# Layer-norm path rewritten in place on the Vector engine, with adapter-weight splitting and the prologue schedule rearranged

A Trainium2 kernel in raw Bass, reviewed for correctness before it was run.

## The reference

~~~python
import numpy as np
import jax
import jax.numpy as jnp
def _softmax(x, axis=-1):
    return jax.nn.softmax(x, axis=axis)
def _gelu(x):
    return jax.nn.gelu(x, approximate=True)
def _silu(x):
    return jax.nn.silu(x)
def _sigmoid(x):
    return jax.nn.sigmoid(x)
def _layernorm(x, axis=-1, eps=1e-05):
    m = jnp.mean(x, axis=axis, keepdims=True)
    v = jnp.var(x, axis=axis, keepdims=True)
    return (x - m) / jnp.sqrt(v + eps)
def _scatter_add(tgt, idx, src, axis=0):
    return tgt.at[idx].add(src)
def _segment_sum(src, seg, n):
    return jax.ops.segment_sum(src, seg, n)
kernel_name = 'mk_cond_resid_d2_seqx_r2_c74ad0'
def setup_inputs(seed: int=0):
    np.random.seed(seed)
    _w = jnp.asarray
    def _rec_inputs():
        import jax
        import jax.numpy as jnp
        _rk = jax.random.key(seed)
        x = -7.109e-05 + 0.9999 * jax.random.normal(jax.random.fold_in(_rk, 1), (16, 512, 512), jnp.float32)
        _lenS = 512 - jax.random.randint(jax.random.fold_in(_rk, 7), (16,), 0, max(1, 512 // 4) + 1, jnp.int32)
        _lenS2 = 512 - jax.random.randint(jax.random.fold_in(_rk, 8), (16,), 0, max(1, 512 // 4) + 1, jnp.int32)
        itok_B_0_8 = jax.random.randint(jax.random.fold_in(_rk, 11), (16,), 0, 9, jnp.int32)
        itok_B_0_7 = jax.random.randint(jax.random.fold_in(_rk, 12), (16,), 0, 8, jnp.int32)
        return (x, itok_B_0_8, itok_B_0_7)
    x, itok_B_0_8, itok_B_0_7 = _rec_inputs()
    def _L0_cond_setup():
        import jax, jax.numpy as jnp
        import numpy as np
        LN_EPS = 1e-05
        key = jax.random.key(seed)
        ks = jax.random.split(key, 8)
        B, S, H, A, L = (32, 1024, 512, 128, 10)
        return {'hidden_states': jax.random.normal(ks[0], (B, S, H), dtype=jnp.float32), 'language_ids': jax.random.randint(ks[1], (B,), 0, L, dtype=jnp.int64), 'W1': jax.random.normal(ks[2], (L, H, A), dtype=jnp.float32) * (1.0 / np.sqrt(H)), 'b1': jnp.zeros((L, A), dtype=jnp.float32), 'W2': jax.random.normal(ks[3], (L, A, H), dtype=jnp.float32) * (1.0 / np.sqrt(A)), 'b2': jnp.zeros((L, H), dtype=jnp.float32), 'gamma': jnp.ones((L, H), dtype=jnp.float32), 'beta': jnp.zeros((L, H), dtype=jnp.float32)}
    _L0_cond_all = _L0_cond_setup()
    _L0_cond_in = {k: v for k, v in _L0_cond_all.items() if k in ('W1', 'b1', 'W2', 'b2', 'gamma', 'beta')}
    del _L0_cond_all
    def _L1_cond_setup():
        import jax, jax.numpy as jnp
        import numpy as np
        IN, HID, OUT, PART, E = (512, 2048, 512, 128, 8)
        B, N = (16, 1024)
        key = jax.random.key(seed)
        ks = jax.random.split(key, 8)
        s1 = 1.0 / np.sqrt(IN)
        s2 = 1.0 / np.sqrt(HID)
        return {'x': jax.random.normal(ks[0], (B, N, IN), dtype=jnp.float32), 'indices': jax.random.randint(ks[1], (B,), 0, E, dtype=jnp.int64), 'W1': jax.random.uniform(ks[2], (IN, HID), jnp.float32, -s1, s1), 'b1': jax.random.uniform(ks[3], (HID,), jnp.float32, -s1, s1), 'W2': jax.random.uniform(ks[4], (HID, OUT - PART), jnp.float32, -s2, s2), 'b2': jax.random.uniform(ks[5], (OUT - PART,), jnp.float32, -s2, s2), 'We': jax.random.uniform(ks[6], (E, HID, PART), jnp.float32, -s2, s2), 'be': jax.random.uniform(ks[7], (E, PART), jnp.float32, -s2, s2)}
    _L1_cond_all = _L1_cond_setup()
    _L1_cond_in = {k: v for k, v in _L1_cond_all.items() if k in ('W1', 'b1', 'W2', 'b2', 'We', 'be')}
    del _L1_cond_all
    return {'x': x, 'itok_B_0_8': itok_B_0_8, 'itok_B_0_7': itok_B_0_7, 'L0_cond_W1': _L0_cond_in['W1'], 'L0_cond_b1': _L0_cond_in['b1'], 'L0_cond_W2': _L0_cond_in['W2'], 'L0_cond_b2': _L0_cond_in['b2'], 'L0_cond_gamma': _L0_cond_in['gamma'], 'L0_cond_beta': _L0_cond_in['beta'], 'L1_cond_W1': _L1_cond_in['W1'], 'L1_cond_b1': _L1_cond_in['b1'], 'L1_cond_W2': _L1_cond_in['W2'], 'L1_cond_b2': _L1_cond_in['b2'], 'L1_cond_We': _L1_cond_in['We'], 'L1_cond_be': _L1_cond_in['be']}
def reference(x, itok_B_0_8, itok_B_0_7, L0_cond_W1, L0_cond_b1, L0_cond_W2, L0_cond_b2, L0_cond_gamma, L0_cond_beta, L1_cond_W1, L1_cond_b1, L1_cond_W2, L1_cond_b2, L1_cond_We, L1_cond_be):
    import jax
    import jax.numpy as jnp
    def _L0_cond_ref(hidden_states, language_ids, W1, b1, W2, b2, gamma, beta):
        import jax, jax.numpy as jnp
        import numpy as np
        LN_EPS = 1e-05
        w1 = W1[language_ids]
        w2 = W2[language_ids]
        h = jnp.einsum('bsh,bha->bsa', hidden_states, w1) + b1[language_ids][:, None, :]
        h = jax.nn.relu(h)
        adapted = jnp.einsum('bsa,bah->bsh', h, w2) + b2[language_ids][:, None, :]
        x = hidden_states + adapted
        mean = jnp.mean(x, axis=-1, keepdims=True)
        var = jnp.mean(jnp.square(x - mean), axis=-1, keepdims=True)
        normed = (x - mean) * jax.lax.rsqrt(var + LN_EPS)
        return normed * gamma[language_ids][:, None, :] + beta[language_ids][:, None, :]
    def _L1_cond_ref(x, indices, W1, b1, W2, b2, We, be):
        import jax, jax.numpy as jnp
        import numpy as np
        IN, HID, OUT, PART, E = (512, 2048, 512, 128, 8)
        B, N = (16, 1024)
        h = jax.nn.gelu(jnp.einsum('bni,ih->bnh', x, W1) + b1, approximate=False)
        shared_x = jnp.einsum('bnh,ho->bno', h, W2) + b2
        We_sel = We[indices]
        be_sel = be[indices]
        expert_x = jnp.einsum('bnh,bhp->bnp', h, We_sel) + be_sel[:, None, :]
        return jnp.concatenate([shared_x, expert_x], axis=-1)
    x = x + _L0_cond_ref(x, itok_B_0_8, L0_cond_W1, L0_cond_b1, L0_cond_W2, L0_cond_b2, L0_cond_gamma, L0_cond_beta)
    x = x + _L1_cond_ref(x, itok_B_0_7, L1_cond_W1, L1_cond_b1, L1_cond_W2, L1_cond_b2, L1_cond_We, L1_cond_be)
    return x
_drawn_inputs = setup_inputs
def setup_inputs(seed=0):
    import zlib
    import numpy as np
    out = dict(_drawn_inputs(seed))
    spreads = {'L0_cond_b1': (0.0, 0.1),
     'L0_cond_b2': (0.0, 0.1),
     'L0_cond_gamma': (1.0, 0.2),
     'L0_cond_beta': (0.0, 0.1)}
    factors = {'L1_cond_b1': 8.0, 'L1_cond_b2': 8.0, 'L1_cond_be': 8.0}
    for name, (base, spread) in spreads.items():
        noise = np.random.default_rng([zlib.crc32(name.encode()), seed]).standard_normal(out[name].shape)
        drawn = base * np.exp(spread * noise) if base else spread * noise
        out[name] = jnp.asarray(drawn.astype(out[name].dtype))
    for name, factor in factors.items():
        out[name] = (out[name] * factor).astype(out[name].dtype)
    return out
~~~

## The kernel before

This version passed the check below.

~~~python
import numpy as np
import concourse.bass as bass
from concourse import mybir
P = 128
class Batch:
    def __init__(self, reg, offset):
        self.reg, self.offset = reg, offset
    def index(self):
        return self.reg + self.offset
    def count(self, per_batch, extra):
        return self.reg * per_batch + (self.offset * per_batch + extra)
def build(nc, xT, x, lang, expert, a_w1, a_b1, a_w2, a_b2, a_gamma, a_beta,
          m_w1, m_b1, m_w2, m_b2, m_we, m_be, out):
    f32, f32r, i32 = mybir.dt.float32, mybir.dt.float32r, mybir.dt.int32
    ALU, ACT = mybir.AluOpType, mybir.ActivationFunctionType
    EPS = 1e-5
    BATCHES, TOK, D = x.shape
    HID = m_b1.shape[0] * m_b1.shape[1]
    SHARED, PART = m_w2.shape[1], m_we.shape[-1]
    LANGS, EXPERTS = a_w1.shape[0], m_we.shape[0]
    KC = D // P
    TT = TOK // P
    HC = HID // P
    LAG = 2
    PAIRS = HC // 2
    def sb(name, shape, dt=f32):
        return nc.alloc_sbuf_tensor(name, shape, dt)
    w1_hi, w1_lo = (sb(f"w1_{h}", [P, HC, KC, P], f32r) for h in ("hi", "lo"))
    w2_hi, w2_lo = (sb(f"w2_{h}", [P, HC, D], f32r) for h in ("hi", "lo"))
    x1T_hi, x1T_lo = (sb(f"x1T_{h}", [P, KC, TOK], f32r) for h in ("hi", "lo"))
    g_raw = sb("g_raw", [P, 2, TOK])
    g_hi, g_lo = (sb(f"g_{h}", [P, 2, TOK], f32r) for h in ("hi", "lo"))
    x1 = sb("x1", [P, TT, D])
    resid = sb("resid", [P, TT, D])
    expert_raw = sb("expert_raw", [P, 2, 2, PART])
    m_bias = sb("m_bias", [P, D])
    m_b1_sb = sb("m_b1_sb", [P, HC])
    xT_raw = sb("xT_raw", [P, 2, TOK])
    xT_hi, xT_lo = (sb(f"xT_{h}", [P, 2, TOK], f32r) for h in ("hi", "lo"))
    x_sb = sb("x_sb", [P, TT, D])
    u = sb("u", [P, 2, D])
    a_w_raw = sb("a_w_raw", [P, 2, D])
    aw1_hi, aw1_lo = (sb(f"aw1_{h}", [P, KC, P], f32r) for h in ("hi", "lo"))
    aw2_hi, aw2_lo = (sb(f"aw2_{h}", [P, D], f32r) for h in ("hi", "lo"))
    h0_raw = xT_raw[:, 0, :]
    h0_hi, h0_lo = (sb(f"h0_{h}", [P, TOK], f32r) for h in ("hi", "lo"))
    b2_bc, gamma_bc, beta_bc = (sb(n, [P, D]) for n in ("b2_bc", "gamma_bc", "beta_bc"))
    a_b1_sb = sb("a_b1_sb", [P, 1])
    stats = sb("stats", [P, 6])
    mean_var = sb("mean_var", [P, 2, 2])
    var_eps = sb("var_eps", [P, 2])
    rstd = sb("rstd", [P, 2])
    spare = sb("spare", [P, 1])
    ones = sb("ones", [P, 1, 1])
    minus_half = sb("minus_half", [P, 1])
    ident = sb("ident", [P, P])
    w_raw = resid
    up = [nc.alloc_psum_tensor(f"up{n}", [P, TOK], f32) for n in range(2)]
    down = [nc.alloc_psum_tensor(f"down{t}", [P, D], f32) for t in range(TT)]
    aux = [nc.alloc_psum_tensor(f"aux{n}", [P, TOK], f32) for n in range(2)]
    def sem(name):
        return nc.alloc_semaphore(name)
    in_xT = [sem(f"in_xT{n}") for n in range(2)]
    in_x = [sem(f"in_x{t}") for t in range(TT)]
    in_aw = [sem(f"in_aw{n}") for n in range(2)]
    in_vec, in_b1, in_mb, in_const = sem("in_vec"), sem("in_b1"), sem("in_mb"), sem("in_const")
    in_e = [sem(f"in_e{n}") for n in range(2)]
    in_w = [sem(f"in_w{n}") for n in range(4)]
    out_done = [sem(f"out_done{t}") for t in range(TT)]
    pe_up, pe_down, pe_y = sem("pe_up"), sem("pe_down"), sem("pe_y")
    pe_a1, pe_a2, pe_tr = sem("pe_a1"), sem("pe_a2"), sem("pe_tr")
    act_g, act_ghi, act_xhi = sem("act_g"), sem("act_ghi"), sem("act_xhi")
    act_h0, act_h0hi, act_x1hi = sem("act_h0"), sem("act_h0hi"), sem("act_x1hi")
    dve_glo, dve_xlo, dve_h0lo, dve_x1lo = sem("dve_glo"), sem("dve_xlo"), sem("dve_h0lo"), sem("dve_x1lo")
    dve_u, dve_st, dve_mv, dve_var, dve_nrm, dve_out = (
        sem(n) for n in ("dve_u", "dve_st", "dve_mv", "dve_var", "dve_nrm", "dve_out"))
    pool_c, pool_ident, pool_aw, pool_awh = sem("pool_c"), sem("pool_ident"), sem("pool_aw"), sem("pool_awh")
    pool_xb, pool_rstd, pool_gm, pool_x1, pool_res = (
        sem(n) for n in ("pool_xb", "pool_rstd", "pool_gm", "pool_x1", "pool_res"))
    pool_eh, pool_e = sem("pool_eh"), sem("pool_e")
    act_whi, dve_w = sem("act_whi"), sem("dve_w")
    def raw(ap):
        return ap.bitcast(f32)
    def three_passes(eng, bank, a_hi, a_lo, b_hi, b_lo, first, last):
        eng.matmul(bank, a_hi, b_hi, start=first, stop=False)
        eng.matmul(bank, a_hi, b_lo, start=False, stop=False)
        return eng.matmul(bank, a_lo, b_hi, start=False, stop=last)
    def pe_up_step(eng, i, j):
        if j >= 2:
            eng.wait_ge(act_g, i.count(HC, j - 1))
        eng.wait_ge(dve_w, 2 * j + 1)
        for k in range(KC):
            if j == 0:
                eng.wait_ge(dve_x1lo, i.count(KC, k + 1))
            last = three_passes(eng, up[j % 2][:, :], w1_hi[:, j, k, :], w1_lo[:, j, k, :],
                                x1T_hi[:, k, :], x1T_lo[:, k, :], k == 0, k == KC - 1)
        last.then_inc(pe_up, 1)
    def pe_down_step(eng, i, j):
        if j == 0:
            eng.wait_ge(dve_out, i.count(TT, 0))
        eng.wait_ge(dve_w, 2 * j + 2)
        if j % 2 == 0:
            eng.wait_ge(pool_e, i.count(PAIRS, j // 2 + 1))
        eng.wait_ge(dve_glo, i.count(HC, j + 1))
        for t in range(TT):
            s = slice(t * P, (t + 1) * P)
            last = three_passes(eng, down[t][:, :], g_hi[:, j % 2, s], g_lo[:, j % 2, s],
                                w2_hi[:, j, :], w2_lo[:, j, :], j == 0, j == HC - 1)
            if j == HC - 1:
                last.then_inc(pe_y, 1)
            elif t == TT - 1:
                last.then_inc(pe_down, 1)
    def pe_adapter_up(eng, m, k):
        if k == 0:
            eng.wait_ge(pool_aw, m.count(2, 1))
        eng.wait_ge(dve_xlo, m.count(KC, k + 1))
        three_passes(eng, aux[0][:, :], aw1_hi[:, k, :], aw1_lo[:, k, :], xT_hi[:, k % 2, :],
                     xT_lo[:, k % 2, :], k == 0, k == KC - 1).then_inc(pe_a1, 1)
    def pe_adapter_down(eng, m, t):
        if t == 0:
            eng.wait_ge(pool_aw, m.count(2, 2))
            eng.wait_ge(dve_h0lo, m.count(1, 1))
        if t >= 2:
            eng.wait_ge(dve_u, m.count(TT, t - 1))
        s = slice(t * P, (t + 1) * P)
        three_passes(eng, aux[(t + 1) % 2][:, :], h0_hi[:, s], h0_lo[:, s],
                     aw2_hi[:, :], aw2_lo[:, :], True, True).then_inc(pe_a2, 1)
    def pe_transpose(eng, m, c):
        if c == 0:
            eng.wait_ge(pool_x1, m.count(TT, TT))
        if c >= 2:
            eng.wait_ge(dve_x1lo, m.count(KC, c - 1))
        for t in range(TT):
            last = eng.transpose(aux[(c + 1) % 2][:, t * P:(t + 1) * P],
                                 x1[:, t, c * P:(c + 1) * P], ident[:, :])
        last.then_inc(pe_tr, 1)
    def act_gelu(eng, i, j):
        eng.wait_ge(pe_up, i.count(HC, j + 1))
        eng.wait_ge(dve_glo, i.count(HC, max(j - 1, 0)))
        eng.activation(g_raw[:, j % 2, :], up[j % 2][:, :], ACT.Gelu,
                       bias=m_b1_sb[:, j:j + 1]).then_inc(act_g, 1)
    def act_gelu_hi(eng, i, j):
        eng.wait_ge(act_g, i.count(HC, j + 1))
        if j >= 2:
            eng.wait_ge(pe_down, i.count(HC - 1, j - 1))
        else:
            eng.wait_ge(pe_y, i.count(TT, 0))
        eng.copy(g_hi[:, j % 2, :], g_raw[:, j % 2, :]).then_inc(act_ghi, 1)
    def weight_tiles(j, n):
        slot = (2 * j + n) % 4
        if n == 0:
            return (w_raw[:, slot, :],
                    *(w[:, j, :, :].rearrange("p k n -> p (k n)") for w in (w1_hi, w1_lo)))
        return (w_raw[:, slot, 0:SHARED], w2_hi[:, j, 0:SHARED], w2_lo[:, j, 0:SHARED])
    def act_weights_hi(eng, j):
        for n in range(2):
            src, hi, _ = weight_tiles(j, n)
            eng.wait_ge(in_w[(2 * j + n) % 4], 16 * ((2 * j + n) // 4 + 1))
            eng.copy(hi, src).then_inc(act_whi, 1)
    def act_xT_hi(eng, m, k):
        eng.wait_ge(in_xT[k % 2], m.count(16 * KC // 2, 16 * (k // 2 + 1)))
        eng.wait_ge(pe_a1, m.count(KC, max(k - 1, 0)))
        eng.copy(xT_hi[:, k % 2, :], xT_raw[:, k % 2, :]).then_inc(act_xhi, 1)
    def act_relu(eng, m):
        eng.wait_ge(pe_a1, m.count(KC, KC))
        eng.wait_ge(dve_xlo, m.count(KC, KC))
        eng.wait_ge(in_b1, m.count(16, 16))
        eng.activation(h0_raw, aux[0][:, :], ACT.Relu, bias=a_b1_sb[:, 0:1]).then_inc(act_h0, 1)
        eng.wait_ge(act_h0, m.count(1, 1))
        eng.wait_ge(pe_a2, m.count(TT, 0))
        eng.copy(h0_hi[:, :], h0_raw).then_inc(act_h0hi, 1)
    def act_x1T_hi(eng, m, c):
        eng.wait_ge(pe_tr, m.count(KC, c + 1))
        eng.wait_ge(pe_up, m.count(HC, 0))
        eng.copy(x1T_hi[:, c, :], aux[(c + 1) % 2][:, :]).then_inc(act_x1hi, 1)
    def dve_gelu_lo(eng, i, j):
        eng.wait_ge(act_ghi, i.count(HC, j + 1))
        eng.tensor_tensor(g_lo[:, j % 2, :], g_raw[:, j % 2, :], raw(g_hi[:, j % 2, :]),
                          ALU.subtract).then_inc(dve_glo, 1)
    def dve_weights_lo(eng, j):
        for n in range(2):
            src, hi, lo = weight_tiles(j, n)
            eng.wait_ge(act_whi, 2 * j + n + 1)
            eng.tensor_tensor(lo, src, raw(hi), ALU.subtract).then_inc(dve_w, 1)
    def dve_xT_lo(eng, m, k):
        eng.wait_ge(act_xhi, m.count(KC, k + 1))
        eng.tensor_tensor(xT_lo[:, k % 2, :], xT_raw[:, k % 2, :], raw(xT_hi[:, k % 2, :]),
                          ALU.subtract).then_inc(dve_xlo, 1)
    def dve_relu_lo(eng, m):
        eng.wait_ge(act_h0hi, m.count(1, 1))
        eng.tensor_tensor(h0_lo[:, :], h0_raw, raw(h0_hi[:, :]), ALU.subtract).then_inc(dve_h0lo, 1)
    def dve_x1T_lo(eng, m, c):
        eng.wait_ge(act_x1hi, m.count(KC, c + 1))
        eng.tensor_tensor(x1T_lo[:, c, :], aux[(c + 1) % 2][:, :], raw(x1T_hi[:, c, :]),
                          ALU.subtract).then_inc(dve_x1lo, 1)
    def dve_moments(eng, m, t):
        s = t % 2
        eng.wait_ge(pe_a2, m.count(TT, t + 1))
        eng.wait_ge(pool_xb, m.count(2 * TT, 2 * t + 1))
        eng.tensor_tensor(u[:, s, :], aux[(t + 1) % 2][:, :], u[:, s, :], ALU.add).then_inc(dve_u, 1)
        eng.wait_ge(dve_u, m.count(TT, t + 1))
        eng.bn_stats(stats[:, :], u[:, s, :]).then_inc(dve_st, 1)
        eng.wait_ge(dve_st, m.count(TT, t + 1))
        eng.memset(spare[:, :], 0.0)
        eng.bn_aggr(mean_var[:, s, :], stats[:, :]).then_inc(dve_mv, 1)
        eng.wait_ge(dve_mv, m.count(TT, t + 1))
        eng.tensor_scalar(var_eps[:, s:s + 1], mean_var[:, s, 1:2], EPS, None, ALU.add).then_inc(dve_var, 1)
    def dve_normalise(eng, m, t):
        s = t % 2
        eng.wait_ge(pool_rstd, m.count(TT, t + 1))
        eng.tensor_scalar(u[:, s, :], u[:, s, :], mean_var[:, s, 0:1], rstd[:, s:s + 1],
                          ALU.subtract, ALU.mult).then_inc(dve_nrm, 1)
    def dve_output(eng, i, t):
        eng.wait_ge(pe_y, i.count(TT, t + 1))
        eng.wait_ge(pool_res, i.count(TT, t + 1))
        eng.tensor_tensor(resid[:, t, :], down[t][:, :], resid[:, t, :], ALU.add).then_inc(dve_out, 1)
    def pool_adapter_weights(eng, m, n):
        hi, lo = ((aw1_hi[:, :, :].rearrange("p k n -> p (k n)"), aw1_lo[:, :, :].rearrange("p k n -> p (k n)"))
                  if n == 0 else (aw2_hi[:, :], aw2_lo[:, :]))
        eng.wait_ge(in_aw[n], m.count(16, 16))
        eng.wait_ge(pe_a1 if n == 0 else pe_a2, m.count(KC if n == 0 else TT, 0))
        eng.tensor_tensor(hi, a_w_raw[:, n, :], ones[:, 0, :].to_broadcast([P, D]), ALU.mult).then_inc(pool_awh, 1)
        eng.wait_ge(pool_awh, m.count(2, n + 1))
        eng.tensor_tensor(lo, a_w_raw[:, n, :], raw(hi), ALU.subtract).then_inc(pool_aw, 1)
    def add_biases(eng, m, t):
        s = t % 2
        eng.wait_ge(in_x[t], m.count(16, 16))
        if t == 0:
            eng.wait_ge(in_vec, m.count(48, 48))
        eng.wait_ge(pool_x1, m.count(TT, max(t - 1, 0)))
        eng.tensor_tensor(u[:, s, :], x_sb[:, t, :], b2_bc[:, :], ALU.add).then_inc(pool_xb, 1)
        eng.wait_ge(pool_xb, m.count(2 * TT, 2 * t + 1))
        eng.tensor_tensor(x_sb[:, t, :], x_sb[:, t, :], beta_bc[:, :], ALU.add).then_inc(pool_xb, 1)
    def pool_rsqrt(eng, m, t):
        s = t % 2
        eng.wait_ge(dve_var, m.count(TT, t + 1))
        eng.wait_ge(dve_nrm, m.count(TT, max(t - 1, 0)))
        eng.tensor_tensor(rstd[:, s:s + 1], var_eps[:, s:s + 1], minus_half[:, :], ALU.pow).then_inc(pool_rstd, 1)
    def pool_finish(eng, m, t, has_last):
        s = t % 2
        eng.wait_ge(dve_nrm, m.count(TT, t + 1))
        eng.tensor_tensor(u[:, s, :], u[:, s, :], gamma_bc[:, :], ALU.mult).then_inc(pool_gm, 1)
        eng.wait_ge(pool_gm, m.count(TT, t + 1))
        eng.wait_ge(pool_xb, m.count(2 * TT, 2 * t + 2))
        if has_last:
            eng.wait_ge(pool_res, m.count(TT, 0))
        eng.wait_ge(pe_tr, m.count(KC, 0))
        eng.tensor_tensor(x1[:, t, :], u[:, s, :], x_sb[:, t, :], ALU.add).then_inc(pool_x1, 1)
    def pool_residual(eng, i, t):
        eng.wait_ge(pool_x1, i.count(TT, TT))
        eng.wait_ge(in_mb, i.count(16, 32))
        eng.wait_ge(out_done[t], i.count(16, 0))
        eng.tensor_tensor(resid[:, t, :], x1[:, t, :], m_bias[:, :], ALU.add).then_inc(pool_res, 1)
    def pool_expert(eng, m, p, has_last):
        js, cols = slice(2 * p, 2 * p + 2), slice(SHARED, D)
        eng.wait_ge(in_e[p % 2], m.count(16 * PAIRS // 2, 16 * (p // 2 + 1)))
        if has_last:
            last = Batch(m.reg, m.offset - 1)
            if p < PAIRS - 1:
                eng.wait_ge(pe_down, last.count(HC - 1, 2 * p + 2))
            else:
                eng.wait_ge(pe_y, last.count(TT, TT))
        eng.tensor_tensor(w2_hi[:, js, cols], expert_raw[:, p % 2, :, :], ones[:, :, :].to_broadcast([P, 2, PART]), ALU.mult).then_inc(pool_eh, 1)
        eng.wait_ge(pool_eh, m.count(PAIRS, p + 1))
        eng.tensor_tensor(w2_lo[:, js, cols], expert_raw[:, p % 2, :, :], raw(w2_hi[:, js, cols]),
                          ALU.subtract).then_inc(pool_e, 1)
    def load_xT(eng, m, k):
        if k < 2:
            eng.wait_ge(dve_xlo, m.count(KC, 0))
            if k == 0:
                eng.wait_ge(dve_h0lo, m.count(1, 0))
        else:
            eng.wait_ge(dve_xlo, m.count(KC, k - 1))
        eng.dma_start(xT_raw[:, k % 2, :], xT[m.index(), k, :, :]).then_inc(in_xT[k % 2], 16)
    def load_adapter(eng, m, language):
        eng.wait_ge(pool_aw, m.count(2, 0))
        eng.dma_start(a_w_raw[:, 0, :], a_w1[language, :, :]).then_inc(in_aw[0], 16)
        eng.dma_start(a_w_raw[:, 1, :], a_w2[language, :, :]).then_inc(in_aw[1], 16)
        eng.wait_ge(act_h0, m.count(1, 0))
        eng.dma_start(a_b1_sb[:, :], a_b1[language, :, :]).then_inc(in_b1, 16)
        eng.wait_ge(pool_x1, m.count(TT, 0))
        for dst, src in ((b2_bc, a_b2), (gamma_bc, a_gamma), (beta_bc, a_beta)):
            eng.dma_start(dst[:, :], src[language, :, :].to_broadcast([P, D])).then_inc(in_vec, 16)
    def load_x(eng, m):
        eng.wait_ge(pool_x1, m.count(TT, 0))
        for t in range(TT):
            eng.dma_start(x_sb[:, t, :], x[m.index(), t * P:(t + 1) * P, :]).then_inc(in_x[t], 16)
    def load_weights(eng, chunks):
        for j in chunks:
            for n in range(2):
                v = 2 * j + n
                if v >= 4:
                    eng.wait_ge(dve_w, v - 3)
                src = m_w1[j, :, :] if n == 0 else m_w2[j * P:(j + 1) * P, :]
                eng.dma_start(w_raw[:, v % 4, 0:src.shape[-1]], src).then_inc(in_w[v % 4], 16)
    def load_expert(eng, m, expert_id, p):
        eng.wait_ge(pool_e, m.count(PAIRS, max(p - 1, 0)))
        eng.dma_start(expert_raw[:, p % 2, :, :], m_we[expert_id, p, :, :, :]).then_inc(in_e[p % 2], 16)
    def load_expert_bias(eng, m, expert_id):
        eng.wait_ge(pool_res, m.count(TT, 0))
        eng.dma_start(m_bias[:, SHARED:D], m_be[expert_id, :, :].to_broadcast([P, PART])).then_inc(in_mb, 16)
    def store(eng, i, t):
        eng.wait_ge(dve_out, i.count(TT, t + 1))
        eng.dma_start(out[i.index(), t * P:(t + 1) * P, :], resid[:, t, :]).then_inc(out_done[t], 16)
    def ids(eng, m):
        language = eng.value_load(lang[0:1, bass.ds(m.index(), 1)], min_val=0, max_val=LANGS - 1)
        expert_id = eng.value_load(expert[0:1, bass.ds(m.index(), 1)], min_val=0, max_val=EXPERTS - 1)
        return language, expert_id
    first = Batch(0, 0)
    EARLY = 6
    def weights_at(j):
        return [w for w in (EARLY + 2 * j, EARLY + 2 * j + 1) if w < HC]
    XT, A1, RELU, A2, LN = 2, 3, 7, 8, 9
    def pe_iteration(eng, i, m):
        for j in range(HC):
            pe_up_step(eng, i, j)
            if m:
                if A1 <= j < A1 + KC:
                    pe_adapter_up(eng, m, j - A1)
                if A2 <= j < A2 + TT:
                    pe_adapter_down(eng, m, j - A2)
                if j >= HC - 2:
                    pe_transpose(eng, m, j - (HC - 2))
            if j >= LAG:
                pe_down_step(eng, i, j - LAG)
        pe_down_step_order = range(HC - LAG, HC)
        for j in pe_down_step_order:
            if m and j == HC - LAG:
                pe_transpose(eng, m, 2)
            if m and j == HC - LAG + 1:
                pe_transpose(eng, m, 3)
            pe_down_step(eng, i, j)
    def act_iteration(eng, i, m):
        for j in range(HC):
            act_gelu(eng, i, j)
            if m and XT <= j < XT + KC:
                act_xT_hi(eng, m, j - XT)
            if m and j == RELU:
                act_relu(eng, m)
            if m and j == HC - 1:
                act_x1T_hi(eng, m, 0)
                act_x1T_hi(eng, m, 1)
            act_gelu_hi(eng, i, j)
            if i is first:
                for w in weights_at(j):
                    act_weights_hi(eng, w)
        if m:
            act_x1T_hi(eng, m, 2)
            act_x1T_hi(eng, m, 3)
    def dve_iteration(eng, i, m):
        for j in range(HC):
            if m:
                if XT <= j < XT + KC:
                    dve_xT_lo(eng, m, j - XT)
                if j == RELU:
                    dve_relu_lo(eng, m)
                if LN < j <= LN + TT:
                    dve_normalise(eng, m, j - LN - 1)
                if LN <= j < LN + TT:
                    dve_moments(eng, m, j - LN)
                if j == HC - 1:
                    dve_x1T_lo(eng, m, 0)
                    dve_x1T_lo(eng, m, 1)
            dve_gelu_lo(eng, i, j)
            if i is first:
                for w in weights_at(j):
                    dve_weights_lo(eng, w)
        if m:
            dve_x1T_lo(eng, m, 2)
            dve_x1T_lo(eng, m, 3)
        for t in range(TT):
            dve_output(eng, i, t)
    def pool_iteration(eng, i, m):
        if not m:
            for t in range(TT):
                pool_residual(eng, i, t)
            return
        for j in range(HC):
            if j < 2:
                pool_adapter_weights(eng, m, j)
            if i is first and j < 4:
                for p in ((2,), (3, 4), (5, 6), (7,))[j]:
                    pool_expert(eng, first, p, False)
            if j == 2 and i is not first:
                for t in range(TT):
                    pool_residual(eng, i, t)
            if j in (4, 5):
                add_biases(eng, m, j - 4)
            if i is first and j == LN:
                eng.wait_ge(dve_w, 2 * HC)
                for t in range(TT):
                    pool_residual(eng, i, t)
            if LN < j <= LN + TT:
                t = j - LN - 1
                pool_finish(eng, m, t, True)
                if t + 2 < TT:
                    add_biases(eng, m, t + 2)
            if LN <= j < LN + TT:
                pool_rsqrt(eng, m, j - LN)
            if j >= 4 and j % 2 == 0:
                pool_expert(eng, m, (j - 4) // 2, True)
        for p in range((HC - 4) // 2, PAIRS):
            pool_expert(eng, m, p, True)
    def sp_iteration(eng, i, m, first_expert=None):
        if m:
            language, expert_id = ids(eng, m)
            load_xT(eng, m, 0)
            load_xT(eng, m, 1)
            if i is first:
                load_weights(eng, weights_at(0))
                load_expert(eng, first, first_expert, 2)
                load_expert(eng, first, first_expert, 3)
            load_adapter(eng, m, language)
            load_x(eng, m)
            if i is first:
                load_expert(eng, first, first_expert, 4)
                load_weights(eng, weights_at(1))
                load_expert(eng, first, first_expert, 5)
                load_expert(eng, first, first_expert, 6)
                load_weights(eng, weights_at(2))
                load_expert(eng, first, first_expert, 7)
            load_xT(eng, m, 2)
            if i is first:
                load_weights(eng, weights_at(3))
            load_xT(eng, m, 3)
            if i is first:
                load_weights(eng, weights_at(4))
            load_expert(eng, m, expert_id, 0)
            load_expert(eng, m, expert_id, 1)
            for p in range(2, PAIRS):
                load_expert(eng, m, expert_id, p)
            load_expert_bias(eng, m, expert_id)
        for t in range(TT):
            store(eng, i, t)
    def run(eng, iteration, *of_first):
        iteration(eng, first, Batch(0, 1), *of_first)
        with eng.Fori(1, BATCHES - 1) as reg:
            iteration(eng, Batch(reg, 0), Batch(reg, 1))
        iteration(eng, Batch(0, BATCHES - 1), None)
    block_ctx = nc.Block()
    with block_ctx as block:
        @block.sync
        def _(eng):
            load_xT(eng, first, 0)
            load_xT(eng, first, 1)
            language, expert_id = ids(eng, first)
            load_adapter(eng, first, language)
            load_xT(eng, first, 2)
            load_xT(eng, first, 3)
            load_x(eng, first)
            load_weights(eng, range(EARLY))
            load_expert(eng, first, expert_id, 0)
            load_expert(eng, first, expert_id, 1)
            eng.dma_start(m_b1_sb[:, :], m_b1).then_inc(in_const, 16)
            eng.dma_start(m_bias[:, 0:SHARED], m_b2.to_broadcast([P, SHARED])).then_inc(in_mb, 16)
            load_expert_bias(eng, first, expert_id)
            run(eng, sp_iteration, expert_id)
            for t in range(TT):
                eng.wait_ge(out_done[t], 16 * BATCHES)
        @block.tensor
        def _(eng):
            for k in range(KC):
                pe_adapter_up(eng, first, k)
            for t in range(TT):
                pe_adapter_down(eng, first, t)
            eng.wait_ge(pool_ident, 1)
            for c in range(KC):
                pe_transpose(eng, first, c)
            run(eng, pe_iteration)
        @block.scalar
        def _(eng):
            for k in range(KC):
                act_xT_hi(eng, first, k)
            act_relu(eng, first)
            for j in range(EARLY):
                act_weights_hi(eng, j)
            for c in range(KC):
                act_x1T_hi(eng, first, c)
            eng.wait_ge(in_const, 16)
            run(eng, act_iteration)
        @block.vector
        def _(eng):
            for k in range(KC):
                dve_xT_lo(eng, first, k)
            dve_relu_lo(eng, first)
            for t in range(TT + 1):
                if 2 <= t < TT:
                    add_biases(eng, first, t)
                if t < TT:
                    dve_moments(eng, first, t)
                if t > 0:
                    dve_normalise(eng, first, t - 1)
            for j in range(EARLY):
                dve_weights_lo(eng, j)
            for c in range(KC):
                dve_x1T_lo(eng, first, c)
            run(eng, dve_iteration)
        @block.gpsimd
        def _(eng):
            eng.memset(minus_half[:, :], -0.5).then_inc(pool_c, 1)
            eng.memset(ident[:, :], 0.0).then_inc(pool_c, 1)
            eng.memset(ones[:, :, :], 1.0).then_inc(pool_c, 1)
            eng.wait_ge(pool_c, 3)
            eng.affine_select(out=ident[:, :], in_=ident[:, :], compare_op=ALU.not_equal, fill=1.0,
                              base=0, pattern=[[-1, P]], channel_multiplier=1).then_inc(pool_ident, 1)
            pool_adapter_weights(eng, first, 0)
            pool_adapter_weights(eng, first, 1)
            add_biases(eng, first, 0)
            add_biases(eng, first, 1)
            for t in range(TT + 1):
                if t < TT:
                    pool_rsqrt(eng, first, t)
                if t > 0:
                    pool_finish(eng, first, t - 1, False)
            pool_expert(eng, first, 0, False)
            pool_expert(eng, first, 1, False)
            run(eng, pool_iteration)
def kernel(x, itok_B_0_8, itok_B_0_7, L0_cond_W1, L0_cond_b1, L0_cond_W2, L0_cond_b2,
           L0_cond_gamma, L0_cond_beta, L1_cond_W1, L1_cond_b1, L1_cond_W2, L1_cond_b2,
           L1_cond_We, L1_cond_be):
    import concourse.bacc as bacc
    from concourse.bass_utils import run_bass_kernel_spmd
    B, S, D = x.shape
    L, _, A = L0_cond_W1.shape
    HID = L1_cond_W1.shape[1]
    E, _, PART = L1_cond_We.shape
    KC, HC = D // P, HID // P
    c = np.ascontiguousarray
    arrays = {
        "xT": c(np.asarray(x).transpose(0, 2, 1).reshape(B, KC, P, S)),
        "x": c(x),
        "lang": c(np.asarray(itok_B_0_8).reshape(1, B)),
        "expert": c(np.asarray(itok_B_0_7).reshape(1, B)),
        "a_w1": c(np.asarray(L0_cond_W1).reshape(L, KC, P, A).transpose(0, 2, 1, 3).reshape(L, P, KC * A)),
        "a_b1": c(np.asarray(L0_cond_b1).reshape(L, A, 1)),
        "a_w2": c(L0_cond_W2),
        "a_b2": c(np.asarray(L0_cond_b2).reshape(L, 1, D)),
        "a_gamma": c(np.asarray(L0_cond_gamma).reshape(L, 1, D)),
        "a_beta": c(np.asarray(L0_cond_beta).reshape(L, 1, D)),
        "m_w1": c(np.asarray(L1_cond_W1).reshape(KC, P, HC, P).transpose(2, 1, 0, 3).reshape(HC, P, KC * P)),
        "m_b1": c(np.asarray(L1_cond_b1).reshape(HC, P).T),
        "m_w2": c(L1_cond_W2),
        "m_b2": c(np.asarray(L1_cond_b2).reshape(1, D - PART)),
        "m_we": c(np.asarray(L1_cond_We).reshape(E, HC // 2, 2, P, PART).transpose(0, 1, 3, 2, 4)),
        "m_be": c(np.asarray(L1_cond_be).reshape(E, 1, PART)),
    }
    nc = bacc.Bacc("TRN2", target_bir_lowering=False, num_devices=1, dynamic_dma_scratch_size=256)
    args = [nc.dram_tensor(n, a.shape, mybir.dt.from_np(a.dtype), kind="ExternalInput").ap()
            for n, a in arrays.items()]
    out = nc.dram_tensor("out", (B, S, D), mybir.dt.float32, kind="ExternalOutput").ap()
    build(nc, *args, out)
    return run_bass_kernel_spmd(nc, [arrays], core_ids=[0]).results[0]["out"]
~~~

## The change

The change removes the `u` staging buffer and builds the first residual layer directly in `x1`. Vector adds the adapter output, takes moments, applies `(x - mean) * gamma`, then finishes with `* rstd + (x + beta)`, while GpSimd keeps only the bias adds and the power for `rstd`. Statistics get one slot per token tile. In the prologue, Vector splits the first batch's adapter weights so that TensorE can start earlier, the vector loads are issued later, and only four weight chunks are split before the steady schedule instead of six.

~~~diff
--- before.py
+++ after.py
@@ -37,20 +37,19 @@
     m_b1_sb = sb("m_b1_sb", [P, HC])
     xT_raw = sb("xT_raw", [P, 2, TOK])
     xT_hi, xT_lo = (sb(f"xT_{h}", [P, 2, TOK], f32r) for h in ("hi", "lo"))
     x_sb = sb("x_sb", [P, TT, D])
-    u = sb("u", [P, 2, D])
     a_w_raw = sb("a_w_raw", [P, 2, D])
     aw1_hi, aw1_lo = (sb(f"aw1_{h}", [P, KC, P], f32r) for h in ("hi", "lo"))
     aw2_hi, aw2_lo = (sb(f"aw2_{h}", [P, D], f32r) for h in ("hi", "lo"))
     h0_raw = xT_raw[:, 0, :]
     h0_hi, h0_lo = (sb(f"h0_{h}", [P, TOK], f32r) for h in ("hi", "lo"))
     b2_bc, gamma_bc, beta_bc = (sb(n, [P, D]) for n in ("b2_bc", "gamma_bc", "beta_bc"))
     a_b1_sb = sb("a_b1_sb", [P, 1])
     stats = sb("stats", [P, 6])
-    mean_var = sb("mean_var", [P, 2, 2])
-    var_eps = sb("var_eps", [P, 2])
-    rstd = sb("rstd", [P, 2])
+    mean_var = sb("mean_var", [P, TT, 2])
+    var_eps = sb("var_eps", [P, TT])
+    rstd = sb("rstd", [P, TT])
     spare = sb("spare", [P, 1])
     ones = sb("ones", [P, 1, 1])
     minus_half = sb("minus_half", [P, 1])
     ident = sb("ident", [P, P])
@@ -71,13 +70,12 @@
     pe_a1, pe_a2, pe_tr = sem("pe_a1"), sem("pe_a2"), sem("pe_tr")
     act_g, act_ghi, act_xhi = sem("act_g"), sem("act_ghi"), sem("act_xhi")
     act_h0, act_h0hi, act_x1hi = sem("act_h0"), sem("act_h0hi"), sem("act_x1hi")
     dve_glo, dve_xlo, dve_h0lo, dve_x1lo = sem("dve_glo"), sem("dve_xlo"), sem("dve_h0lo"), sem("dve_x1lo")
-    dve_u, dve_st, dve_mv, dve_var, dve_nrm, dve_out = (
-        sem(n) for n in ("dve_u", "dve_st", "dve_mv", "dve_var", "dve_nrm", "dve_out"))
-    pool_c, pool_ident, pool_aw, pool_awh = sem("pool_c"), sem("pool_ident"), sem("pool_aw"), sem("pool_awh")
-    pool_xb, pool_rstd, pool_gm, pool_x1, pool_res = (
-        sem(n) for n in ("pool_xb", "pool_rstd", "pool_gm", "pool_x1", "pool_res"))
+    dve_u, dve_st, dve_mv, dve_var, dve_gm, dve_x1, dve_out = (
+        sem(n) for n in ("dve_u", "dve_st", "dve_mv", "dve_var", "dve_gm", "dve_x1", "dve_out"))
+    pool_c, pool_ident, aw_split, aw_rounded = sem("pool_c"), sem("pool_ident"), sem("aw_split"), sem("aw_rounded")
+    pool_xb, pool_rstd, pool_res = sem("pool_xb"), sem("pool_rstd"), sem("pool_res")
     pool_eh, pool_e = sem("pool_eh"), sem("pool_e")
     act_whi, dve_w = sem("act_whi"), sem("dve_w")
     def raw(ap):
         return ap.bitcast(f32)
@@ -111,24 +109,24 @@
             elif t == TT - 1:
                 last.then_inc(pe_down, 1)
     def pe_adapter_up(eng, m, k):
         if k == 0:
-            eng.wait_ge(pool_aw, m.count(2, 1))
+            eng.wait_ge(aw_split, m.count(2, 1))
         eng.wait_ge(dve_xlo, m.count(KC, k + 1))
         three_passes(eng, aux[0][:, :], aw1_hi[:, k, :], aw1_lo[:, k, :], xT_hi[:, k % 2, :],
                      xT_lo[:, k % 2, :], k == 0, k == KC - 1).then_inc(pe_a1, 1)
     def pe_adapter_down(eng, m, t):
         if t == 0:
-            eng.wait_ge(pool_aw, m.count(2, 2))
+            eng.wait_ge(aw_split, m.count(2, 2))
             eng.wait_ge(dve_h0lo, m.count(1, 1))
         if t >= 2:
             eng.wait_ge(dve_u, m.count(TT, t - 1))
         s = slice(t * P, (t + 1) * P)
         three_passes(eng, aux[(t + 1) % 2][:, :], h0_hi[:, s], h0_lo[:, s],
                      aw2_hi[:, :], aw2_lo[:, :], True, True).then_inc(pe_a2, 1)
     def pe_transpose(eng, m, c):
         if c == 0:
-            eng.wait_ge(pool_x1, m.count(TT, TT))
+            eng.wait_ge(dve_x1, m.count(TT, TT))
         if c >= 2:
             eng.wait_ge(dve_x1lo, m.count(KC, c - 1))
         for t in range(TT):
             last = eng.transpose(aux[(c + 1) % 2][:, t * P:(t + 1) * P],
@@ -193,62 +191,52 @@
         eng.wait_ge(act_x1hi, m.count(KC, c + 1))
         eng.tensor_tensor(x1T_lo[:, c, :], aux[(c + 1) % 2][:, :], raw(x1T_hi[:, c, :]),
                           ALU.subtract).then_inc(dve_x1lo, 1)
     def dve_moments(eng, m, t):
-        s = t % 2
         eng.wait_ge(pe_a2, m.count(TT, t + 1))
-        eng.wait_ge(pool_xb, m.count(2 * TT, 2 * t + 1))
-        eng.tensor_tensor(u[:, s, :], aux[(t + 1) % 2][:, :], u[:, s, :], ALU.add).then_inc(dve_u, 1)
+        eng.wait_ge(pool_xb, m.count(2 * TT, 2 * t + 2))
+        eng.tensor_tensor(x1[:, t, :], aux[(t + 1) % 2][:, :], x1[:, t, :], ALU.add).then_inc(dve_u, 1)
         eng.wait_ge(dve_u, m.count(TT, t + 1))
-        eng.bn_stats(stats[:, :], u[:, s, :]).then_inc(dve_st, 1)
+        eng.bn_stats(stats[:, :], x1[:, t, :]).then_inc(dve_st, 1)
         eng.wait_ge(dve_st, m.count(TT, t + 1))
         eng.memset(spare[:, :], 0.0)
-        eng.bn_aggr(mean_var[:, s, :], stats[:, :]).then_inc(dve_mv, 1)
+        eng.bn_aggr(mean_var[:, t, :], stats[:, :]).then_inc(dve_mv, 1)
         eng.wait_ge(dve_mv, m.count(TT, t + 1))
-        eng.tensor_scalar(var_eps[:, s:s + 1], mean_var[:, s, 1:2], EPS, None, ALU.add).then_inc(dve_var, 1)
-    def dve_normalise(eng, m, t):
-        s = t % 2
+        eng.tensor_scalar(var_eps[:, t:t + 1], mean_var[:, t, 1:2], EPS, None, ALU.add).then_inc(dve_var, 1)
+        eng.scalar_tensor_tensor(out=x1[:, t, :], in0=x1[:, t, :], scalar=mean_var[:, t, 0:1],
+                                 in1=gamma_bc[:, :], op0=ALU.subtract, op1=ALU.mult).then_inc(dve_gm, 1)
+    def dve_finish(eng, m, t):
         eng.wait_ge(pool_rstd, m.count(TT, t + 1))
-        eng.tensor_scalar(u[:, s, :], u[:, s, :], mean_var[:, s, 0:1], rstd[:, s:s + 1],
-                          ALU.subtract, ALU.mult).then_inc(dve_nrm, 1)
+        eng.wait_ge(dve_gm, m.count(TT, t + 1))
+        eng.scalar_tensor_tensor(out=x1[:, t, :], in0=x1[:, t, :], scalar=rstd[:, t:t + 1],
+                                 in1=x_sb[:, t, :], op0=ALU.mult, op1=ALU.add).then_inc(dve_x1, 1)
     def dve_output(eng, i, t):
         eng.wait_ge(pe_y, i.count(TT, t + 1))
         eng.wait_ge(pool_res, i.count(TT, t + 1))
         eng.tensor_tensor(resid[:, t, :], down[t][:, :], resid[:, t, :], ALU.add).then_inc(dve_out, 1)
-    def pool_adapter_weights(eng, m, n):
+    def split_adapter_weights(eng, m, n):
         hi, lo = ((aw1_hi[:, :, :].rearrange("p k n -> p (k n)"), aw1_lo[:, :, :].rearrange("p k n -> p (k n)"))
                   if n == 0 else (aw2_hi[:, :], aw2_lo[:, :]))
         eng.wait_ge(in_aw[n], m.count(16, 16))
         eng.wait_ge(pe_a1 if n == 0 else pe_a2, m.count(KC if n == 0 else TT, 0))
-        eng.tensor_tensor(hi, a_w_raw[:, n, :], ones[:, 0, :].to_broadcast([P, D]), ALU.mult).then_inc(pool_awh, 1)
-        eng.wait_ge(pool_awh, m.count(2, n + 1))
-        eng.tensor_tensor(lo, a_w_raw[:, n, :], raw(hi), ALU.subtract).then_inc(pool_aw, 1)
-    def add_biases(eng, m, t):
-        s = t % 2
+        eng.tensor_tensor(hi, a_w_raw[:, n, :], ones[:, 0, :].to_broadcast([P, D]), ALU.mult).then_inc(aw_rounded, 1)
+        eng.wait_ge(aw_rounded, m.count(2, n + 1))
+        eng.tensor_tensor(lo, a_w_raw[:, n, :], raw(hi), ALU.subtract).then_inc(aw_split, 1)
+    def pool_biases(eng, m, t):
         eng.wait_ge(in_x[t], m.count(16, 16))
         if t == 0:
             eng.wait_ge(in_vec, m.count(48, 48))
-        eng.wait_ge(pool_x1, m.count(TT, max(t - 1, 0)))
-        eng.tensor_tensor(u[:, s, :], x_sb[:, t, :], b2_bc[:, :], ALU.add).then_inc(pool_xb, 1)
+            if m is not first:
+                eng.wait_ge(pool_res, m.count(TT, 0))
+            eng.wait_ge(pe_tr, m.count(KC, 0))
+        eng.tensor_tensor(x1[:, t, :], x_sb[:, t, :], b2_bc[:, :], ALU.add).then_inc(pool_xb, 1)
         eng.wait_ge(pool_xb, m.count(2 * TT, 2 * t + 1))
         eng.tensor_tensor(x_sb[:, t, :], x_sb[:, t, :], beta_bc[:, :], ALU.add).then_inc(pool_xb, 1)
     def pool_rsqrt(eng, m, t):
-        s = t % 2
         eng.wait_ge(dve_var, m.count(TT, t + 1))
-        eng.wait_ge(dve_nrm, m.count(TT, max(t - 1, 0)))
-        eng.tensor_tensor(rstd[:, s:s + 1], var_eps[:, s:s + 1], minus_half[:, :], ALU.pow).then_inc(pool_rstd, 1)
-    def pool_finish(eng, m, t, has_last):
-        s = t % 2
-        eng.wait_ge(dve_nrm, m.count(TT, t + 1))
-        eng.tensor_tensor(u[:, s, :], u[:, s, :], gamma_bc[:, :], ALU.mult).then_inc(pool_gm, 1)
-        eng.wait_ge(pool_gm, m.count(TT, t + 1))
-        eng.wait_ge(pool_xb, m.count(2 * TT, 2 * t + 2))
-        if has_last:
-            eng.wait_ge(pool_res, m.count(TT, 0))
-        eng.wait_ge(pe_tr, m.count(KC, 0))
-        eng.tensor_tensor(x1[:, t, :], u[:, s, :], x_sb[:, t, :], ALU.add).then_inc(pool_x1, 1)
+        eng.tensor_tensor(rstd[:, t:t + 1], var_eps[:, t:t + 1], minus_half[:, :], ALU.pow).then_inc(pool_rstd, 1)
     def pool_residual(eng, i, t):
-        eng.wait_ge(pool_x1, i.count(TT, TT))
+        eng.wait_ge(dve_x1, i.count(TT, TT))
         eng.wait_ge(in_mb, i.count(16, 32))
         eng.wait_ge(out_done[t], i.count(16, 0))
         eng.tensor_tensor(resid[:, t, :], x1[:, t, :], m_bias[:, :], ALU.add).then_inc(pool_res, 1)
     def pool_expert(eng, m, p, has_last):
@@ -272,18 +260,19 @@
         else:
             eng.wait_ge(dve_xlo, m.count(KC, k - 1))
         eng.dma_start(xT_raw[:, k % 2, :], xT[m.index(), k, :, :]).then_inc(in_xT[k % 2], 16)
     def load_adapter(eng, m, language):
-        eng.wait_ge(pool_aw, m.count(2, 0))
+        eng.wait_ge(aw_split, m.count(2, 0))
         eng.dma_start(a_w_raw[:, 0, :], a_w1[language, :, :]).then_inc(in_aw[0], 16)
         eng.dma_start(a_w_raw[:, 1, :], a_w2[language, :, :]).then_inc(in_aw[1], 16)
+    def load_vectors(eng, m, language):
         eng.wait_ge(act_h0, m.count(1, 0))
         eng.dma_start(a_b1_sb[:, :], a_b1[language, :, :]).then_inc(in_b1, 16)
-        eng.wait_ge(pool_x1, m.count(TT, 0))
+        eng.wait_ge(dve_x1, m.count(TT, 0))
         for dst, src in ((b2_bc, a_b2), (gamma_bc, a_gamma), (beta_bc, a_beta)):
             eng.dma_start(dst[:, :], src[language, :, :].to_broadcast([P, D])).then_inc(in_vec, 16)
     def load_x(eng, m):
-        eng.wait_ge(pool_x1, m.count(TT, 0))
+        eng.wait_ge(dve_x1, m.count(TT, 0))
         for t in range(TT):
             eng.dma_start(x_sb[:, t, :], x[m.index(), t * P:(t + 1) * P, :]).then_inc(in_x[t], 16)
     def load_weights(eng, chunks):
         for j in chunks:
@@ -306,9 +295,9 @@
         language = eng.value_load(lang[0:1, bass.ds(m.index(), 1)], min_val=0, max_val=LANGS - 1)
         expert_id = eng.value_load(expert[0:1, bass.ds(m.index(), 1)], min_val=0, max_val=EXPERTS - 1)
         return language, expert_id
     first = Batch(0, 0)
-    EARLY = 6
+    EARLY = 4
     def weights_at(j):
         return [w for w in (EARLY + 2 * j, EARLY + 2 * j + 1) if w < HC]
     XT, A1, RELU, A2, LN = 2, 3, 7, 8, 9
     def pe_iteration(eng, i, m):
@@ -353,10 +342,8 @@
                 if XT <= j < XT + KC:
                     dve_xT_lo(eng, m, j - XT)
                 if j == RELU:
                     dve_relu_lo(eng, m)
-                if LN < j <= LN + TT:
-                    dve_normalise(eng, m, j - LN - 1)
                 if LN <= j < LN + TT:
                     dve_moments(eng, m, j - LN)
                 if j == HC - 1:
                     dve_x1T_lo(eng, m, 0)
@@ -364,8 +351,10 @@
             dve_gelu_lo(eng, i, j)
             if i is first:
                 for w in weights_at(j):
                     dve_weights_lo(eng, w)
+            if m and LN <= j < LN + TT:
+                dve_finish(eng, m, j - LN)
         if m:
             dve_x1T_lo(eng, m, 2)
             dve_x1T_lo(eng, m, 3)
         for t in range(TT):
@@ -376,26 +365,22 @@
                 pool_residual(eng, i, t)
             return
         for j in range(HC):
             if j < 2:
-                pool_adapter_weights(eng, m, j)
+                split_adapter_weights(eng, m, j)
             if i is first and j < 4:
                 for p in ((2,), (3, 4), (5, 6), (7,))[j]:
                     pool_expert(eng, first, p, False)
             if j == 2 and i is not first:
                 for t in range(TT):
                     pool_residual(eng, i, t)
-            if j in (4, 5):
-                add_biases(eng, m, j - 4)
-            if i is first and j == LN:
+            if i is first and j == LN - 2:
                 eng.wait_ge(dve_w, 2 * HC)
                 for t in range(TT):
                     pool_residual(eng, i, t)
-            if LN < j <= LN + TT:
-                t = j - LN - 1
-                pool_finish(eng, m, t, True)
-                if t + 2 < TT:
-                    add_biases(eng, m, t + 2)
+            biases = LN - 1 if i is first else 4
+            if biases <= j < biases + TT:
+                pool_biases(eng, m, j - biases)
             if LN <= j < LN + TT:
                 pool_rsqrt(eng, m, j - LN)
             if j >= 4 and j % 2 == 0:
                 pool_expert(eng, m, (j - 4) // 2, True)
@@ -410,8 +395,9 @@
                 load_weights(eng, weights_at(0))
                 load_expert(eng, first, first_expert, 2)
                 load_expert(eng, first, first_expert, 3)
             load_adapter(eng, m, language)
+            load_vectors(eng, m, language)
             load_x(eng, m)
             if i is first:
                 load_expert(eng, first, first_expert, 4)
                 load_weights(eng, weights_at(1))
@@ -446,8 +432,9 @@
             language, expert_id = ids(eng, first)
             load_adapter(eng, first, language)
             load_xT(eng, first, 2)
             load_xT(eng, first, 3)
+            load_vectors(eng, first, language)
             load_x(eng, first)
             load_weights(eng, range(EARLY))
             load_expert(eng, first, expert_id, 0)
             load_expert(eng, first, expert_id, 1)
@@ -479,20 +466,19 @@
             eng.wait_ge(in_const, 16)
             run(eng, act_iteration)
         @block.vector
         def _(eng):
-            for k in range(KC):
-                dve_xT_lo(eng, first, k)
+            dve_xT_lo(eng, first, 0)
+            dve_xT_lo(eng, first, 1)
+            split_adapter_weights(eng, first, 0)
+            dve_xT_lo(eng, first, 2)
+            dve_xT_lo(eng, first, 3)
+            split_adapter_weights(eng, first, 1)
             dve_relu_lo(eng, first)
-            for t in range(TT + 1):
-                if 2 <= t < TT:
-                    add_biases(eng, first, t)
-                if t < TT:
-                    dve_moments(eng, first, t)
-                if t > 0:
-                    dve_normalise(eng, first, t - 1)
-            for j in range(EARLY):
-                dve_weights_lo(eng, j)
+            for t in range(TT):
+                dve_moments(eng, first, t)
+                dve_weights_lo(eng, t)
+                dve_finish(eng, first, t)
             for c in range(KC):
                 dve_x1T_lo(eng, first, c)
             run(eng, dve_iteration)
         @block.gpsimd
@@ -502,17 +488,12 @@
             eng.memset(ones[:, :, :], 1.0).then_inc(pool_c, 1)
             eng.wait_ge(pool_c, 3)
             eng.affine_select(out=ident[:, :], in_=ident[:, :], compare_op=ALU.not_equal, fill=1.0,
                               base=0, pattern=[[-1, P]], channel_multiplier=1).then_inc(pool_ident, 1)
-            pool_adapter_weights(eng, first, 0)
-            pool_adapter_weights(eng, first, 1)
-            add_biases(eng, first, 0)
-            add_biases(eng, first, 1)
-            for t in range(TT + 1):
-                if t < TT:
-                    pool_rsqrt(eng, first, t)
-                if t > 0:
-                    pool_finish(eng, first, t - 1, False)
+            for t in range(TT):
+                pool_biases(eng, first, t)
+            for t in range(TT):
+                pool_rsqrt(eng, first, t)
             pool_expert(eng, first, 0, False)
             pool_expert(eng, first, 1, False)
             run(eng, pool_iteration)
 def kernel(x, itok_B_0_8, itok_B_0_7, L0_cond_W1, L0_cond_b1, L0_cond_W2, L0_cond_b2,
~~~

## The check

The check is the build for the chip, then a run in the instruction-level simulator with its race detector on. The run must end, and the outputs must be finite and agree with the reference within bounds. The ways it can end:

A. it passes
B. a data race: two accesses to the same memory (SBUF, PSUM or DRAM) that nothing orders, a PSUM bank conflict among them
C. a semaphore race: a wait that different increments can meet, or an increment or clear that is not ordered with a wait and can change what the wait sees
D. deadlock or hang: instructions wait on each other for ever, whether the build finds the cycle, the simulator stops, or the run times out
E. NaN or inf turns up in an output or on the way
F. wrong values: finite, but they differ from the reference by more than the check allows
G. a read of memory that was never written or still holds another tile's data, or an access out of bounds
H. the build refuses the kernel: no space, an operand or instruction that the hardware rules do not allow, or a check of the builder such as low-precision accumulation
I. the chip stops the program with an error

## The review, before the run

**Constants read by a new engine (least trusted place).** `split_adapter_weights` multiplies by `ones[:, 0, :].to_broadcast([P, D])`. `ones` is written only by GpSimd: `eng.memset(ones[:, :, :], 1.0).then_inc(pool_c, 1)`. Before the change GpSimd also did the first split, after its own `eng.wait_ge(pool_c, 3)`. Now `@block.vector` calls `split_adapter_weights(eng, first, 0)`.

Its waits are `in_aw[0] >= 16` and `pe_a1 >= 0`. Earlier on Vector, `dve_xT_lo` waits `act_xhi`. ScalarE's copy behind that waits `in_xT`, and SP's loads behind that wait `dve_xlo >= 0` or `aw_split >= 0`. No link in this chain comes from GpSimd.

The Trainium skill's architecture page says that engines are independent and synchronise only through semaphores. So the memset and the Vector read have no order. The memset will probably finish first, because the read sits behind DMAs, so the value is likely right. A detector that follows semaphores must still report the pair.

**Weight chunk counts.** `EARLY` goes from 6 to 4. `weights_at(j)` now gives 4,5 / 6,7 / 8,9 / 10,11 / 12,13 / 14,15 for j = 0..5. ScalarE and Vector loop over all j and so expect chunks 14 and 15 at j = 5. SP still calls only `weights_at(0)` to `weights_at(4)`, so 14 and 15 are never loaded.

`act_weights_hi(14)` waits `in_w[0] >= 16 * (28 // 4 + 1) = 128`. Slot 0 gets the even chunks 0..12, seven loads, so it stops at 112. ScalarE therefore blocks for ever in the first iteration. This is a certain hang, but it comes well after the first adapter split.

**Adapter semaphores.** `aw_split` and `aw_rounded` are incremented by Vector for the first batch and by GpSimd afterwards. GpSimd's next split waits for `in_aw` to reach 32. SP issues that load only after `aw_split >= 2`, so the two producers are ordered. Safe.

**`x1` reuse.** `pool_biases` overwrites `x1` after `pool_res >= m.count(TT, 0)` and `pe_tr >= m.count(KC, 0)`. Both readers are finished by then. The check at `t == 0` covers later tiles, since GpSimd issues in order. In the first iteration the residual runs at j = 7 and the biases at 8..11. Safe.

**Vector dependencies.** The add, `bn_stats`, `bn_aggr`, and the two consumers of `mean_var` are separated by `dve_u`, `dve_st` and `dve_mv`. `dve_finish` waits `dve_gm` and `pool_rstd`. Safe.

**Statistics slots.** `var_eps[t]` is rewritten after the previous `dve_finish`, which waited for the power. `rstd[t]` is rewritten after `dve_var`. That follows the previous finish through `dve_x1`, `pe_tr`, `act_x1hi` and Vector's own wait. Safe.

**`x_sb`, `b2_bc`, `gamma_bc`, `beta_bc`.** Reloads wait `dve_x1 >= m.count(TT, 0)`. `dve_moments` waits `pool_xb` at `2t + 2`, so both bias reads precede the finish. Safe.

**Cross-engine cycles.** `dve_finish` at j = 11 needs `rstd` tile 2. GpSimd reaches it after expert pair 3, which needs `pe_down` of step 7. That step needs `dve_glo >= 8`, which Vector has already passed. No cycle here.

**PSUM.** `aux` is still guarded by `dve_u`, and the transposes wait `dve_x1 >= m.count(TT, TT)`, which comes after Vector's last `aux` read. Safe.

**Space and numerics.** Removing `u` frees 4 KiB per partition and the larger statistics cost a few bytes. `(x - mean) * gamma * rstd + (x + beta)` equals the reference, with only rounding reordered.

Two faults remain. The unordered `ones` read occurs in the prologue, a few DMAs into the run. The missing chunks stop the program only at step 5 of the first iteration. A detector that reports on access names the read first; one that looks only at actual overlap would leave the hang.

Chances: A 1%, B 63%, C 2%, D 30%, E 1%, F 1%, G 1%, H 1%, I 0%.

Forecast: B

## The result

The version failed with a data race.

~~~text
RaceCondition: Single-core race (core 0)
READ(ones) without proper synchronization with prior op WRITE(ones) which is Pool instruction #7, but this READ is only synchronized with Pool instructions through #4.
Prior Instruction I-3219 :  PL Memset out=[dt.float32@ones_set:[[1, 128], [1, 1]]] mode=Const constant=1065353216  update:S[pool_c]++1
Current Instruction I-2722 : DVE TensorTensor wait:S[pe_a1]>=0 out=[dt.float32r@aw1_hi_set:[[512, 128], [1, 512]]] in=[dt.float32@a_w_raw_set:[[1024, 128], [1, 512]], dt.float32@ones_set:[[1, 128], [0, 512]]] op=AluOpType.mult  update:S[aw_rounded]++1
~~~

## The repair

A later version passed the same check. Against the failing version:

~~~diff
--- before.py
+++ after.py
@@ -410,7 +410,7 @@
                 load_weights(eng, weights_at(3))
             load_xT(eng, m, 3)
             if i is first:
-                load_weights(eng, weights_at(4))
+                load_weights(eng, weights_at(4) + weights_at(5))
             load_expert(eng, m, expert_id, 0)
             load_expert(eng, m, expert_id, 1)
             for p in range(2, PAIRS):
@@ -469,6 +469,7 @@
         def _(eng):
             dve_xT_lo(eng, first, 0)
             dve_xT_lo(eng, first, 1)
+            eng.wait_ge(pool_c, 3)
             split_adapter_weights(eng, first, 0)
             dve_xT_lo(eng, first, 2)
             dve_xT_lo(eng, first, 3)
~~~

## Which parts matter

Each of these was run through the same check:

- only the part of the repair at lines 413 to 413 (from `load_weights(eng, weights_at(4))`) of the failing version: failed with a data race, as before
- only the part of the repair at lines 472 to 472 (from `split_adapter_weights(eng, first, 0)`) of the failing version: deadlocked ("DeadlockException: Deadlock detected! / simulate(): machine quiescent with 17 timeline(s) still parked — deadlock: /   core 0 I-2312: parked on SemWait { wait: SyncWait { sync_type: semaphore, id: 114, ant_name: Some("in_w0"), wait_mode: sem_ge_imm, wait_value: Some(128), wait_reg: None }, receive_overhead_ns: 8 }")

## Why

**Cause.** The fault is a read of `ones` by an engine that never waited for it to be written. `ones` has one writer, on GpSimd: `eng.memset(ones[:, :, :], 1.0).then_inc(pool_c, 1)`. The change made Vector split the first batch's adapter weights, so `split_adapter_weights(eng, first, 0)` now stands in `@block.vector`. It reads `ones[:, 0, :].to_broadcast([P, D])`.

Before the change the same read ran on GpSimd, after that engine's own `eng.wait_ge(pool_c, 3)`. The helper was renamed and its first-batch calls moved to Vector, but that wait stayed behind in `@block.gpsimd`.

**How the message arises.** Vector's history before the read holds two `dve_xT_lo` calls, which wait on `act_xhi`. It also holds the helper's waits on `in_aw[0]` and on `pe_a1` with a count of 0. The `act_xhi` increments come from ScalarE copies that wait on `in_xT`, and those loads come from SP. SP's own waits at that point have a count of 0. Nothing in this chain carries an increment that GpSimd makes after its memset.

The tool says exactly this. The write is Pool instruction #7, and the read is ordered only after Pool instructions through #4. The printed read has `out=` on `aw1_hi` and `S[pe_a1]>=0`, so it is the rounding multiply of the `n == 0` split. What supplies the ordering through #4 is not shown.

**The line that removes it.** The repair puts `eng.wait_ge(pool_c, 3)` before the first split on Vector. `pool_c` is raised once by each of three memsets, and three is the sum of all of them. A value of 3 can therefore be met only when the `ones` memset has completed. This is a real order and not a way of quieting the check. It also covers `split_adapter_weights(eng, first, 1)`, which follows on the same engine. Later batches split on GpSimd, behind GpSimd's own wait.

**The other line.** `load_weights(eng, weights_at(4) + weights_at(5))` has nothing to do with the race. Alone it failed with the same race. It cures a second fault of the same change.

With `EARLY = 4`, `weights_at(j)` for j = 0 to 5 gives chunks 4,5 / 6,7 / 8,9 / 10,11 / 12,13 / 14,15. ScalarE and Vector loop over every j and so expect all of them. SP stopped at `weights_at(4)`, so chunks 14 and 15 were never loaded. With the old `EARLY = 6`, `weights_at(4)` was 14,15 and five calls were enough.

`act_weights_hi` for chunk 14 waits on `in_w[0]` for 16 * (28 // 4 + 1) = 128. Slot 0 receives the even chunks 0 to 12, seven loads, which makes 112. ScalarE reaches this wait at j = 5 of the first iteration. SP has no later line that would raise the semaphore, so this is a missing increment and not a cycle.

The run with only the `pool_c` wait confirms it: it deadlocked, parked on `in_w0` with `wait_value: Some(128)`. In the failing version the race was reported first and hid this hang. Both lines are needed to pass, but only the wait answers the reported failure.

**Not settled.** The runs do not show whether the memset had in fact finished by the time of the read in simulated time.

## On a chip

The code gives Vector no order after the memset, and the Trainium skill's architecture page says that engines run in parallel and synchronise only through semaphores, so a late memset would let Vector multiply the weights by stale bytes. The read stands behind several DMAs, so the memset would probably win in practice; no run shown measures that. The separate missing loads of chunks 14 and 15 would leave ScalarE waiting on the chip too, by the code's own count.

## The review in hindsight

The review named the fault and the letter. The deciding step was to ask which engine now reads `ones`, and then to follow each wait ahead of that read back to its source: "No link in this chain comes from GpSimd." The tool's message names the same pair of instructions.

It also worked out the second fault with the right numbers, 128 wanted against 112 supplied. The partial run with only the `pool_c` wait confirmed the hang by parking on `in_w0` at 128.

It ranked the two by place in the program, the read in the prologue and the hang at step 5 of the first iteration. That order decided for B over D, and the result bears it out. The 30% left on D rested on doubt whether the detector reports an unordered pair that does not overlap in time; the review said so openly. The runs show no real flaw in the argument.

## What to carry to other kernels

When a helper moves to another engine, list every operand it reads, constants included, and find the wait on the new engine that orders each one after its writer; program order on the old engine does not move with it. When a tuning constant such as a prefetch depth changes, recount every loop or hand-written list of calls that depends on it, on the producer's side as well as the consumer's. After one fault is found, keep looking: here a race hid a hang, and each repair line alone still failed.
